# A change to a kernel

A Trainium2 kernel in raw Bass. Each change is traced through the code before it is run; then its result is given, and at the end why.

## The inputs

The reference program's inputs, by name, type and shape:

~~~text
L0_attn_x: float32 [2, 512, 256]
L0_attn_Wq: float32 [3, 256, 256]
L0_attn_Wk: float32 [3, 256, 256]
L0_attn_Wv: float32 [3, 256, 256]
L0_attn_fc_w: float32 [256, 256]
L0_attn_fc_b: float32 [256]
L0_ffn_W_up: float32 [1024, 256]
L0_ffn_W_gate: float32 [1024, 256]
L0_ffn_W_down: float32 [256, 1024]
L1_attn_W_Q: float32 [16, 256, 128]
L1_attn_W_K: float32 [16, 256, 128]
L1_attn_W_V: float32 [16, 256, 128]
L1_attn_W_O: float32 [16, 128, 256]
L1_attn_b_Q: float32 [16, 128]
L1_attn_b_K: float32 [16, 128]
L1_attn_b_V: float32 [16, 128]
L1_attn_b_O: float32 [256]
L1_ffn_weight: float32 [256, 256]
L1_ffn_bias: float32 [256]
~~~

## The kernel

This version passes the check below. Parts that the changes do not touch are left out, as marked.

~~~python
from contextlib import ExitStack
import concourse.bass as bass
from concourse import mybir
F32 = mybir.dt.float32
F32R = mybir.dt.float32r
BF16 = mybir.dt.bfloat16
ALU = mybir.AluOpType
ACT = mybir.ActivationFunctionType
AX = mybir.AxisListType
RADD = bass.bass_isa.ReduceOp.add
P = 128
D = 256
KD = D // P
HALVES = 2
SEQ = 512
CT = SEQ // P
TILES = HALVES * CT
EPS = 1e-5
H0 = 3
WARM = 8
DE = 1024
ECH = DE // P
FFN_STEPS = HALVES * ECH
QUAD = P // CT
V_GROUPS = 3
MOVED = 10
STORES = 16 * 2
LOADS = 16 * CT
H1 = 16
DH = 128
PAIRS = H1 // 2
WINDOWS = 2 * H1
QSCALE = float(1.0 / (DH ** 0.5))
MASKED = 1e30
HIGHEST = 3.0e38
W_COLS = KD * 2 * DH
PACK = 4 * W_COLS
BIASES = 6
QMAX = 127.0
QMIN = -128.0
ROUND = 1.5 * 2.0 ** 23
def build(nc, x, wq0, wk0, wv0, fcT, fcb, wupT, wgateT, wdownT, pack1, bias_all, bo1, qw, qb, out):
    ctx = ExitStack()
    with ctx:
        def sb(name, shape, dt=F32, where=ctx):
            return where.enter_context(nc.sbuf_tensor(name, shape, dt))
        def sem(name):
            return ctx.enter_context(nc.semaphore(name))
        X = sb("X", [P, TILES, D])
        XN = sb("XN", [P, CT, D])
# ... lines 51 to 111 left out
        BT = [sb(f"BT{i}", [P, MOVED, P], F32, memb) for i in range(2)]
        MV = [sb(f"MV{i}", [P, MOVED, P], F32, memb) for i in range(2)]
# ... lines 114 to 117 left out
        XQT = sb("XQT", [P, TILES, KD, P], BF16)
        OUT = sb("OUT", [P, TILES, D])
# ... lines 120 to 125 left out
        SM = sb("SM", [P, 2, SEQ])
        PR = sb("PR", [P, CT, SEQ])
# ... lines 128 to 130 left out
        SIL = sb("SIL", [P, 3, SEQ], F32, memf)
        HID = sb("HID", [P, 3, SEQ], F32, memf)
# ... lines 133 to 136 left out
        Z_lo = [sb(f"Z_lo{i}", [P, 2, SEQ], F32R) for i in range(2)]
        nmax1 = sb("nmax1", [P, CT])
        sum1 = sb("sum1", [P, CT])
        rec1 = sb("rec1", [P, CT])
        xam = sb("xam", [P, TILES])
        xs = sb("xs", [P, TILES])
        xinv = sb("xinv", [P, TILES])
        W_hi = [W_hi0, sb("W_hi1", [P, 3, KD, 2 * DH], F32R)]
        W_lo = [W_lo0, sb("W_lo1", [P, 3, KD, 2 * DH], F32R)]
        WO_hi = [WO_hi0, sb("WO_hi1", [P, 2, D], F32R)]
        WO_lo = [WO_lo0, sb("WO_lo1", [P, 2, D], F32R)]
        turned_dram = nc.dram_tensor("turned_dram", (2, P, MOVED, P), F32, kind="Internal").ap()
        bank = [ctx.enter_context(nc.psum_tensor(f"bank{i}", [P, 512], F32)) for i in range(8)]
        ld_x = [sem(f"ld_x{b}") for b in range(HALVES)]
        ld_qk0 = [sem(f"ld_qk0_{h}") for h in range(H0)]
        ld_v0 = [sem(f"ld_v0_{h}") for h in range(H0)]
        ld_fc, ld_bias, ld_qw = sem("ld_fc"), sem("ld_bias"), sem("ld_qw")
        warm_set = sem("warm_set")
        ld_w = [sem(f"ld_w{i}") for i in range(3)]
        ld_pack = [sem(f"ld_pack{i}") for i in range(4)]
        st_out = sem("st_out")
        table_set = sem("table_set")
        pool_step, consts, masks = sem("pool_step"), sem("consts"), sem("masks")
        ln_stats, ln_aggr, ln_var = sem("ln_stats"), sem("ln_aggr"), sem("ln_var")
        ln_rstd, ln_norm = sem("ln_rstd"), sem("ln_norm")
        xt_psum, xt_hi, xt_lo = sem("xt_psum"), sem("xt_hi"), sem("xt_lo")
        x_biased, x_added = sem("x_biased"), sem("x_added")
        qw_step, qw_diag = sem("qw_step"), sem("qw_diag")
        qw_psum, qw_done = sem("qw_psum"), sem("qw_done")
        pj0_psum, pj0_hi, pj0_done = sem("pj0_psum"), sem("pj0_hi"), sem("pj0_done")
        s0_psum, s0_max, s0_exp = sem("s0_psum"), sem("s0_max"), sem("s0_exp")
        e0_hi, e0_lo, r0 = sem("e0_hi"), sem("e0_lo"), sem("r0")
        o0_psum = sem("o0_psum")
        t_abs, t_sum, t_step, t_neg, t_ready = (sem(n) for n in ("t_abs", "t_sum", "t_step", "t_neg", "t_ready"))
        up_psum, gate_psum, silu_done, prod_done = (sem(n) for n in ("up_psum", "gate_psum", "silu_done", "prod_done"))
        hid_hi, hid_lo, down_done = sem("hid_hi"), sem("hid_lo"), sem("down_done")
        wa_hi, wa_dve, wa_pool = sem("wa_hi"), sem("wa_dve"), sem("wa_pool")
        wb_dve, wb_pool, bias_ready = sem("wb_dve"), sem("wb_pool"), sem("bias_ready")
        ld_bias1 = sem("ld_bias1")
        pj_psum, pj_hi, pj_lo = sem("pj_psum"), sem("pj_hi"), sem("pj_lo")
        s_psum, s_max, s_exp, s_rec, p_norm = (sem(n) for n in ("s_psum", "s_max", "s_exp", "s_rec", "p_norm"))
        t_psum, pt_hi, t_free = sem("t_psum"), sem("pt_hi"), sem("t_free")
        bt_done = sem("bt_done")
        stored = [sem(f"stored{i}") for i in range(2)]
        moved = [sem(f"moved{i}") for i in range(2)]
        mv_hi, mv_lo = sem("mv_hi"), sem("mv_lo")
        z_psum, z_hi, z_free = sem("z_psum"), sem("z_hi"), sem("z_free")
        o_psum, o_free = sem("o_psum"), sem("o_free")
        q_absmax, q_scale, q_inv, q_clip, q_round = (
            sem(n) for n in ("q_absmax", "q_scale", "q_inv", "q_clip", "q_round"))
        q_ready, qt_psum, qt_done, y_psum = (sem(n) for n in ("q_ready", "qt_psum", "qt_done", "y_psum"))
        y_scaled, y_weighted = sem("y_scaled"), sem("y_weighted")
        y_product = sem("y_product")
        y_done = sem("y_done")
        block = ctx.enter_context(nc.Block())
        def steps(text):
            return [(step[0], int(step[1])) for step in text.split()]
        FIRST_MOVED, LAST_MOVED = 0, WINDOWS - 7
        STEADY_PE = (steps("S0 Q0 S1 O0 S2 K1 S3 V2 B0"),
                     steps("S0 Q0 S1 O0 S2 K1 S3 V2 B0"))
        STEADY_ACT = (steps("C3 S0 C2 Q0 S1 C1 C0 S2 K1 S3 V2 B0"),
                      steps("C3 S0 C2 Q0 S1 C1 C0 S2 K1 S3 V2 B0"))
        STEADY_DVE = (steps("S0 U3 S1 Q0 S2 O0 G0 G1 G2 G3 R0 S3 K1 U0 U1 R1 U2 V2 B0"),
                      steps("S0 U3 S1 Q0 S2 O0 G0 G1 G2 G3 R0 S3 K1 U0 U1 R1 U2 V2 B0"))
        EVEN_PE = steps("T0 T1 S0 O0 T2 T3 S1 Q0 S2 O1 K1 A0 S3 V2")
        EVEN_ACT = steps("T0 T1 W2 S0 T2 T3 S1 Q0 S2 K1 A0 S3")
        EVEN_DVE = steps("T0 T1 S0 W2 O0 T2 T3 S1 Q0 S2 O1 R0 K1 S3 A0 R1")
        ODD_PE = steps("T0 T1 S0 Q0 T2 T3 S1 S2 K1 A0 S3 V2")
        ODD_ACT = steps("T0 T1 W2 S0 Q0 T2 T3 S1 S2 K1 A0 S3")
        PE_ORDER = {w: STEADY_PE[w % 2] for w in range(1, LAST_MOVED + 1)} | {
            0: steps("S0 S1 Q0 S2 K1 S3 V2"),
            WINDOWS - 6: steps("T0 T1 S0 O0 S1 T2 T3 Q0 S2 K1 B0 S3 V2 A0"),
            WINDOWS - 5: EVEN_PE,
            WINDOWS - 4: EVEN_PE,
            WINDOWS - 3: ODD_PE,
            WINDOWS - 2: steps("T0 T1 S0 S1 O0 S2 T2 T3 S3 O1"),
            WINDOWS - 1: steps("T0 T1 B0 T2 A0 T3 O0 A1 O1 I0 I1")}
        ACT_ORDER = {w: STEADY_ACT[w % 2] for w in range(1, LAST_MOVED + 1)} | {
            0: steps("W2 S0 S1 Q0 S2 K1 S3 V2"),
            WINDOWS - 6: steps("T0 T1 S0 C3 C2 C1 C0 S1 T2 Q0 S2 T3 K1 B0 S3 A0"),
            WINDOWS - 5: EVEN_ACT,
            WINDOWS - 4: EVEN_ACT,
            WINDOWS - 3: ODD_ACT,
            WINDOWS - 2: steps("T0 T1 S0 S1 T2 S2 T3 W2 S3"),
            WINDOWS - 1: steps("T0 T1 B0 T2 A0 T3 A1 X0 I0 I1")}
        DVE_ORDER = {w: STEADY_DVE[w % 2] for w in range(1, LAST_MOVED)} | {
            0: steps("U3 S0 W2 S1 Q0 S2 R0 S3 K1 U0 U1 R1 U2 V2"),
            LAST_MOVED: steps("S0 U3 S1 Q0 S2 O0 G0 G1 G2 G3 R0 S3 K1 R1 V2 B0"),
            WINDOWS - 6: steps("S0 T0 T1 O0 S1 G3 T2 Q0 S2 T3 R0 K1 B0 S3 R1 A0"),
            WINDOWS - 5: EVEN_DVE,
            WINDOWS - 4: steps("T0 T1 S0 W2 O0 T2 T3 S1 L0 Q0 S2 O1 L1 R0 K1 S3 A0 R1 L2"),
            WINDOWS - 3: steps("T0 T1 S0 W2 N0 Q0 T2 T3 S1 N1 S2 R0 K1 N2 S3 A0 R1 N3"),
            WINDOWS - 2: steps("T0 T1 S0 S1 X0 S2 T2 R0 T3 W2 S3 O0 R1 X1 X2 O1"),
            WINDOWS - 1: steps("T0 T1 B0 T2 A0 T3 X3 O0")}
        ORDERS = {"pe": PE_ORDER, "act": ACT_ORDER, "dve": DVE_ORDER}
        HALF_OF = [b for _ in range(PAIRS - 2) for b in range(HALVES)] + [0, 0, 1, 1]
        PAIR_OF = [p for p in range(PAIRS - 2) for _ in range(HALVES)] + [PAIRS - 2, PAIRS - 1] * 2
        FIRST_GROUP = [PAIR_OF.index(p) for p in range(PAIRS)]
        def place(w):
            return PAIR_OF[w // 2], HALF_OF[w // 2], w % 2
        def loads_v(w):
            return w % 2 == 0 and w // 2 + 1 in FIRST_GROUP[1:]
        def loads_k(w):
            return w % 2 == 1 and (w + 3) // 2 in FIRST_GROUP[1:]
        def loads_o(w):
            if w == WINDOWS - 6:
                return PAIRS - 1
            return PAIR_OF[(w + 1) // 2] if w % 2 == 1 and (w + 1) // 2 in FIRST_GROUP[1:PAIRS - 1] else 0
        def s_bank(w, c):
            return bank[2 + c] if by_dma(w) and by_dma(w - 1) else bank[2 + c % 2]
        def by_dma(w):
            return FIRST_MOVED <= w <= LAST_MOVED
        def moved_blocks(c):
            return slice((0, 1, 3, 6)[c], (1, 3, 6, MOVED)[c])
        def moved_windows(w):
            return max(0, min(w, LAST_MOVED + 1) - FIRST_MOVED)
        def turns(w):
            return CT * (w - moved_windows(w))
        def out_part(w, c):
            if w > LAST_MOVED + 2:
                return w // 2 - (w < WINDOWS - 1), c
            if w == LAST_MOVED + 2:
                return w // 2 - 1, c
            return (w - 3) // 2 if w % 2 else (w - 4) // 2, 1 - w % 2
        def window_work(engine, w):
            for kind, c in ORDERS[engine][w]:
                if w <= 2 and kind == "O":
                    continue
                yield kind, c
        LN_BANKS = {0: (0, 1), 1: (0, 1), 2: (0, 1), 3: (0, 1), 4: (0, 1), 5: (6, 7)}
        GF_USES = 2 * H0
        def y_use(s, j):
            return GF_USES + (j if s == 0 else 2 + 6 * (s - 1) + CT + j)
        def v_use(s, m):
            return GF_USES + 2 + 6 * s + m
        def pj0_bank(use):
            return bank[3 + use % 3]
        QUANTISED = ((0, CT), (CT, CT + 2), (CT + 2, TILES))
        Y_BANKS = (1, 0, 1, 0, 2, 1, 3, 0)
        def q_bank(t, n=1):
            k = (0, 1, 6, 4)[t // 2]
            return bank[k][:].bitcast(BF16)[:, t % 2 * D:(t % 2 + n) * D]
        GROUPS = ((0, CT), (CT, CT + 2), (CT + 2, TILES))
        def out_bank(g, r):
            last_groups = {WINDOWS // 2 - 2: 0, WINDOWS // 2 - 1: 5}
            return bank[last_groups.get(g, 7) if r == 1 else 7]
        def split_mm(pe, dst, a_hi, a_lo, b_hi, b_lo, first, last, share=False):
            pe.matmul(dst, a_hi, b_hi, start=first, stop=False, skip_group_check=share)
            pe.matmul(dst, a_hi, b_lo, start=False, stop=False, skip_group_check=share)
            return pe.matmul(dst, a_lo, b_hi, start=False, stop=last, skip_group_check=share)
        def half_cols(b, c=0, n=CT):
            return slice(b * SEQ + c * P, b * SEQ + (c + n) * P)
        @block.sync
        def _(sp):
            for h in range(H0):
                sp.dma_start(Wk_sb[:, KD * h:KD * (h + 1), :],
                             wk0[h].rearrange("(k p) e -> p k e", p=P)).then_inc(ld_qk0[h], 16)
            sp.dma_start(X[:, 0:CT, :], x[0].rearrange("(c p) d -> p c d", p=P)).then_inc(ld_x[0], 16)
            for h in range(H0):
                sp.dma_start(Wv_sb[:, KD * h:KD * (h + 1), :],
                             wv0[h].rearrange("(k p) e -> p k e", p=P)).then_inc(ld_v0[h], 16)
            sp.dma_start(X[:, CT:TILES, :], x[1].rearrange("(c p) d -> p c d", p=P)).then_inc(ld_x[1], 16)
            for dst, row in ((fcb_bc, fcb), (bo_bc, bo1), (qb_bc, qb)):
                sp.dma_start(dst[:], row.rearrange("(a d) -> a d", a=1).to_broadcast([P, D])).then_inc(ld_bias, 16)
            sp.dma_start(qw_sb[:], qw.rearrange("(k p) d -> p k d", p=P)).then_inc(ld_qw, 16)
            for i, w in enumerate((wupT, wgateT)):
                sp.dma_start(wraw[:, i, :].rearrange("p (k e) -> p k e", k=KD),
                             w.rearrange("(k p) e -> p k e", p=P)).then_inc(ld_w[i], 16)
            sp.dma_start(wraw[:, 2, :].rearrange("p (k d) -> p k d", k=ECH),
                         wdownT.rearrange("(k p) d -> p k d", p=P)).then_inc(ld_w[2], 16)
            def load_part(p, part):
                cols = slice(part * W_COLS, (part + 1) * W_COLS)
                sp.dma_start(stage[:, cols], pack1[p][:, cols]).then_inc(ld_pack[part], 16)
            for part in range(4):
                load_part(0, part)
            sp.dma_start(bias1[:].rearrange("p a b -> p (a b)"), bias_all[:, :]).then_inc(ld_bias1, 16)
            sp.wait_ge(wa_dve, 1)
            load_part(1, 0)
            sp.wait_ge(wa_pool, 2)
            load_part(1, 1)
            load_part(1, 2)
            sp.wait_ge(wb_pool, 1)
            load_part(1, 3)
            for w in range(FIRST_MOVED, LAST_MOVED + 1):
                if w >= FIRST_MOVED + 2:
                    sp.wait_ge(moved[w % 2], LOADS * ((w - FIRST_MOVED) // 2))
                for blocks, turned in ((slice(0, 6), 3), (slice(6, MOVED), 4)):
# ... lines 324 to 329 left out
                for j in range(CT):
                    sp.dma_start(MV[w % 2][j * QUAD:(j + 1) * QUAD, :, :].rearrange("r b (i c) -> r b i c", i=CT),
                                 turned_dram[w % 2].rearrange("(i r) b (j c) -> j r b i c", i=CT, j=CT)[j]
                                 ).then_inc(moved[w % 2], 16)
                q = PAIR_OF[(w + 3) // 2] if loads_k(w) else PAIRS
                if q < PAIRS - 1:
                    sp.wait_ge(wa_dve, q + 1)
                    load_part(q + 1, 0)
                q = PAIR_OF[w // 2 + 1] if loads_v(w) else PAIRS
                if q < PAIRS - 1:
                    sp.wait_ge(wa_pool, 2 * q + 2)
# ... lines 341 to 354 left out
        def _(pe):
            def layernorm_turn(k):
                b = k % 2
                b0, b1 = LN_BANKS[k]
                for c in range(CT):
                    pe.wait_ge(ln_norm, CT * k + c + 1)
                    for j, bk in enumerate((b0, b1)):
                        mm = pe.transpose(bank[bk][:, c * P:(c + 1) * P], XN[:, c, j * P:(j + 1) * P], ident[:])
                mm.then_inc(xt_psum, 1)
# ... lines 364 to 366 left out
            for g in range(GF_USES):
                h = g % H0
                if g < H0:
                    pe.wait_ge(ld_qk0[h], 32)
                else:
                    pe.wait_ge(ld_v0[h], 16)
                    pe.wait_ge(ld_fc, 16)
# ... lines 374 to 379 left out
                for e in range(KD):
                    for d in range(KD):
                        if g < H0:
                            lhs, rhs = Wq_sb[:, KD * h + d, e * P:(e + 1) * P], Wk_sb[:, KD * h + d, :]
                        else:
                            lhs, rhs = Wv_sb[:, KD * h + d, e * P:(e + 1) * P], fcT_sb[:, d, :]
                        mm = pe.matmul(dst[:, e * D:(e + 1) * D], lhs, rhs, start=(d == 0), stop=(d == KD - 1))
                mm.then_inc(pj0_psum, 1)
            def int8_weights():
                pe.wait_ge(qw_diag, 1)
                for j in range(KD):
                    mm = pe.matmul(bank[6][:, j * P:(j + 1) * P], ones[:], diag[:, j, :], start=True, stop=True)
                mm.then_inc(qw_psum, 1)
                pe.wait_ge(qw_diag, 2)
                turned = bank[7][:].bitcast(BF16)
                for o in range(KD):
                    for d in range(KD):
                        mm = pe.transpose(turned[:, d * D + o * P:d * D + (o + 1) * P],
                                          wq_b[:, o, d * P:(d + 1) * P], ident_b[:])
                mm.then_inc(qw_psum, 1)
            def project_y(s):
                b, h = divmod(s, H0)
                pe.wait_ge(xt_lo, 2 * (b + 1))
                for j in range(KD):
                    use = y_use(s, j)
                    pe.wait_ge(pj0_done, use - 2)
                    for k in range(KD):
                        mm = split_mm(pe, pj0_bank(use)[:], GF_hi[:, h, k, j * P:(j + 1) * P],
                                      GF_lo[:, h, k, j * P:(j + 1) * P], XT_hi[:, k, half_cols(b)],
                                      XT_lo[:, k, half_cols(b)], k == 0, k == KD - 1)
                    mm.then_inc(pj0_psum, 1)
            def scores0(s, m):
                b, h = divmod(s, H0)
                i = CT * s + m
                if i >= 3:
                    pe.wait_ge(s0_exp, i - 2)
                if i == 2 * CT:
                    pe.wait_ge(xt_lo, 4)
                for k in range(KD):
                    mm = split_mm(pe, bank[i % 3][:], XT_hi[:, k, half_cols(b, m, 1)], XT_lo[:, k, half_cols(b, m, 1)],
                                  Y_hi[:, k, :], Y_lo[:, k, :], k == 0, k == KD - 1)
                mm.then_inc(s0_psum, 1)
            def values0(s, m):
                b, h = divmod(s, H0)
                use = v_use(s, m)
                pe.wait_ge(pj0_done, use - 2)
                for k in range(KD):
                    mm = split_mm(pe, pj0_bank(use)[:, 0:D], XT_hi[:, k, half_cols(b, m, 1)],
                                  XT_lo[:, k, half_cols(b, m, 1)], GF_hi[:, H0 + h, k, :], GF_lo[:, H0 + h, k, :],
                                  k == 0, k == KD - 1)
                mm.then_inc(pj0_psum, 1)
# ... lines 431 to 446 left out
            for s in range(steps0):
# ... lines 448 to 460 left out
                if s + 1 < steps0:
                    project_y(s + 1)
                    if s == 1:
                        pe.wait_ge(s0_exp, 2 * CT)
                        layernorm_turn(1)
                else:
                    pe.wait_ge(s0_exp, CT * steps0)
                    layernorm_turn(2)
# ... lines 469 to 483 left out
            def down(q):
                b, e = divmod(q, ECH)
                pe.wait_ge(hid_lo, q + 1)
                if e == 0:
                    pe.wait_ge(x_added, CT * (HALVES + b))
                for c in range(CT):
                    dst = bank[6 + c // 2][:, (c % 2) * D:(c % 2 + 1) * D]
                    pe.matmul(dst, HID_hi[:, q % 3, c * P:(c + 1) * P], T_down[:, e, :],
                              start=(e == 0 and c % 2 == 0), stop=False, skip_group_check=True)
                    mm = pe.matmul(dst, HID_lo[:, q % 3, c * P:(c + 1) * P], T_down[:, e, :],
                                   start=False, stop=(e == ECH - 1), skip_group_check=True)
                mm.then_inc(down_done, 1)
# ... lines 496 to 504 left out
            def project_qk(w, which):
                p, b, h = place(w)
                if 3 * w + which >= 2:
                    pe.wait_ge(pj_lo, 3 * w + which - 1)
                for k in range(KD):
                    cols = slice(h * DH, (h + 1) * DH)
                    mm = split_mm(pe, bank[(3 * w + which) % 2][:], W_hi[p % 2][:, which, k, cols],
                                  W_lo[p % 2][:, which, k, cols], XT_hi[:, k, half_cols(b)],
                                  XT_lo[:, k, half_cols(b)], k == 0, k == KD - 1)
                mm.then_inc(pj_psum, 1)
            def project_v(w):
                p, b, part = place(w)
                pe.wait_ge(pj_lo, 3 * w + 1)
                for i in range(2):
                    c = 2 * part + i
                    for k in range(KD):
                        mm = split_mm(pe, bank[(3 * w + 2) % 2][:, i * 2 * DH:(i + 1) * 2 * DH],
                                      XT_hi[:, k, half_cols(b, c, 1)], XT_lo[:, k, half_cols(b, c, 1)],
                                      W_hi[p % 2][:, 2, k, :], W_lo[p % 2][:, 2, k, :], k == 0, k == KD - 1)
                mm.then_inc(pj_psum, 1)
            def scores(w, c):
# ... lines 526 to 528 left out
                if by_dma(w) and by_dma(w - 1):
                    pe.wait_ge(s_max, 4 * w + c - (3 if w > FIRST_MOVED + 1 else 1 if c < 2 else 2))
                elif not (w == 0 and c < 2):
                    pe.wait_ge(s_max, 4 * w + c - 1)
# ... lines 533 to 539 left out
            def turn(w, c):
                pe.wait_ge(p_norm, 4 * w + c + 1)
                if turns(w) > 0 or c > 1:
                    pe.wait_ge(t_free, turns(w) + c - 1)
                for j in range(c + 1):
                    mm = pe.transpose(bank[4 + c % 2][:, j * P:(j + 1) * P], PR[:, c, j * P:(j + 1) * P], ident[:])
                mm.then_inc(t_psum, 1)
            def attend(w):
                g, h = divmod(w, 2)
                if by_dma(w):
                    pe.wait_ge(mv_lo, CT * moved_windows(w + 1))
                else:
                    pe.wait_ge(t_free, turns(w + 1))
                pe.wait_ge(z_free, w + 1)
# ... lines 554 to 562 left out
            def attend_half(r):
                w = WINDOWS - 1
                g, h = divmod(w, 2)
                pe.wait_ge(t_free, turns(w) + 2 + 2 * r)
                for j in range(2 * r + 2):
                    cols = slice(max(2 * r, j) * P, 2 * (r + 1) * P)
                    v = (slice(None), CT * (g % V_GROUPS) + j, slice(h * DH, (h + 1) * DH))
                    mm = split_mm(pe, bank[2 + r][:, cols], V_hi[v], V_lo[v], PT_hi[w % 2][:, j, cols],
                                  PT_lo[w % 2][:, j, cols],
                                  j == 0, j == 2 * r + 1, share=True)
                mm.then_inc(z_psum, 1)
# ... lines 574 to 588 left out
            def int8_turn(t0, t1):
                for t in range(t0, t1):
                    pe.wait_ge(q_ready, t + 1)
                    for k in range(KD):
                        mm = pe.transpose(q_bank(t)[:, k * P:(k + 1) * P], XQ_b[:, t, k * P:(k + 1) * P], ident_b[:])
                    mm.then_inc(qt_psum, 1)
            def int8_product(t0, t1):
                for t in range(t0, t1):
                    pe.wait_ge(qt_done, CT if t < CT else t + 1)
                    if t >= 2:
                        pe.wait_ge(y_scaled, min(t - 1, CT))
                    for k in range(KD):
                        mm = pe.matmul(bank[Y_BANKS[t]][:, 0:D], XQT[:, t, k, :], wqT[:, k, :],
                                       start=(k == 0), stop=(k == KD - 1))
                    mm.then_inc(y_psum, 1)
            def window(w):
                p = PAIR_OF[w // 2]
                for kind, c in window_work("pe", w):
# ... lines 607 to 621 left out
                    elif kind in "QK":
                        q = PAIR_OF[w // 2 + 1]
                        if kind == "K":
                            pe.wait_ge(wa_pool, 2 * q + 1)
                        else:
                            pe.wait_ge(wa_dve, q + 1)
                        if kind == "Q" and w == 0:
# ... lines 629 to 657 left out
        def _(act):
# ... lines 659 to 662 left out
            def layernorm_hi(k):
                b = k % 2
                act.wait_ge(xt_psum, k + 1)
                for j, bk in enumerate(LN_BANKS[k]):
                    act.copy(XT_hi[:, j, half_cols(b)], bank[bk][:]).then_inc(xt_hi, 1)
            for g in range(GF_USES):
                act.wait_ge(pj0_psum, g + 1)
                act.mul(GF_hi[:, g, :, :].rearrange("p k e -> p (k e)"), pj0_bank(g)[:],
                        1.0 / D ** 0.5 if g < H0 else 1.0 / H0).then_inc(pj0_hi, 1)
                if g == H0 + 1:
                    layernorm_hi(0)
            def y_hi(s):
                for j in range(KD):
                    use = y_use(s, j)
                    act.wait_ge(pj0_psum, use + 1)
                    act.copy(Y_hi[:, j, :], pj0_bank(use)[:]).then_inc(pj0_hi, 1)
            y_hi(0)
            for s in range(HALVES * H0):
                def exp0(m):
                    i = CT * s + m
                    act.wait_ge(s0_max, i + 1)
                    if s > 0:
                        act.wait_ge(e0_lo, CT * (s - 1) + m + 1)
                    act.activation(E0[:, m, :], bank[i % 3][:], ACT.Exp, bias=nmax0[:, m:m + 1], scale=1.0,
                                   accum_out=sum0[:, m:m + 1]).then_inc(s0_exp, 1)
                def e_hi(m):
                    act.wait_ge(s0_exp, CT * s + m + 1)
                    act.copy(E0_hi[:, m, :], E0[:, m, :]).then_inc(e0_hi, 1)
                def v_hi(m):
                    use = v_use(s, m)
                    act.wait_ge(pj0_psum, use + 1)
                    act.wait_ge(r0, CT * s + m + 1)
                    act.activation(V0_hi[:, m, :], pj0_bank(use)[:, 0:D], ACT.Copy,
                                   scale=rec0[:, m:m + 1]).then_inc(pj0_hi, 1)
# ... lines 697 to 718 left out
            def silu(q):
                act.wait_ge(up_psum, q + 1)
                if q >= 3:
                    act.wait_ge(prod_done, q - 2)
                act.activation(SIL[:, q % 3, :], bank[2 + q % 2][:], ACT.Silu, scale=tscale[:, 0:1]).then_inc(silu_done, 1)
            def hidden_hi(q):
                act.wait_ge(prod_done, q + 1)
                if q >= 3:
                    act.wait_ge(down_done, q - 2)
                act.copy(HID_hi[:, q % 3, :], HID[:, q % 3, :]).then_inc(hid_hi, 1)
# ... lines 729 to 743 left out
            def project_hi(w, which):
                p, b, h = place(w)
                act.wait_ge(pj_psum, 3 * w + which + 1)
                src = bank[(3 * w + which) % 2][:]
                if which == 2:
                    t0 = CT * (w // 2 % V_GROUPS) + 2 * h
                    ins = act.copy(V_hi[:, t0:t0 + 2, :].rearrange("p t e -> p (t e)"), src)
                else:
                    dst = (Q_hi, K_hi)[which][:, w % 2, :]
                    ins = act.activation(dst, src, ACT.Identity, bias=bias1[:, p, 2 * which + h:2 * which + h + 1],
                                         scale=1.0)
                ins.then_inc(pj_hi, 1)
            def exp1(w, c):
                act.wait_ge(s_max, 4 * w + c + 1)
                act.activation(PR[:, c, 0:(c + 1) * P], SM[:, c % 2, 0:(c + 1) * P], ACT.Exp,
                               bias=nmax1[:, c:c + 1], scale=-1.0, accum_out=sum1[:, c:c + 1]).then_inc(s_exp, 1)
            def probs_hi(w, c):
                act.wait_ge(t_psum, turns(w) + c + 1)
                act.copy(PT_hi[w % 2][:, 0:c + 1, c * P:(c + 1) * P],
                         bank[4 + c % 2][:, 0:(c + 1) * P].rearrange("p (j q) -> p j q", q=P)).then_inc(pt_hi, 1)
            def moved_hi(w, c):
                if c == CT - 1:
                    act.wait_ge(moved[w % 2], LOADS * ((w - FIRST_MOVED) // 2 + 1))
                act.copy(PT_hi[w % 2][:, 0:c + 1, c * P:(c + 1) * P], MV[w % 2][:, moved_blocks(c), :]).then_inc(mv_hi, 1)
            def z_high(w):
                p, b, h = place(w)
                g = w // 2
                act.wait_ge(z_psum, w + 1)
                act.activation(Z_hi[g % 2][:, h, :], bank[6][:], ACT.Identity, bias=bias1[:, p, 4 + h:5 + h],
                               scale=1.0).then_inc(z_hi, 1)
            def z_high_half(r):
                p, b, h = place(WINDOWS - 1)
                g = WINDOWS // 2 - 1
                cols = slice(2 * r * P, 2 * (r + 1) * P)
                act.wait_ge(z_psum, WINDOWS + r)
                act.activation(Z_hi[g % 2][:, h, cols], bank[2 + r][:, cols], ACT.Identity, bias=bias1[:, p, 4 + h:5 + h],
                               scale=1.0).then_inc(z_hi, 1)
            def quantised(g):
                t0, t1 = QUANTISED[g]
                act.wait_ge(q_round, g + 1)
                for t in range(t0, t1, 2):
                    act.activation(XQ_b[:, t:t + 2, :], XQ2[:, t % CT:t % CT + 2, :], ACT.Copy, bias=-ROUND,
                                   scale=1.0).then_inc(q_ready, 2)
            def int8_turned(g):
                for t in range(*QUANTISED[g], 2):
                    act.wait_ge(qt_psum, t + 2)
                    act.copy(XQT[:, t:t + 2, :, :].rearrange("p t k n -> p (t k n)"), q_bank(t, 2)).then_inc(qt_done, 2)
# ... lines 791 to 799 left out
            def scale_tokens():
                act.wait_ge(q_scale, 1)
                for t in range(CT):
                    act.wait_ge(y_psum, t + 1)
                    act.activation(OUT[:, t, :], bank[Y_BANKS[t]][:, 0:D], ACT.Copy,
                                   scale=xs[:, t:t + 1]).then_inc(y_scaled, 1)
# ... lines 806 to 838 left out
        def _(pool):
# ... lines 840 to 850 left out
            def rstd(k, c0=0, c1=CT):
                pool.wait_ge(ln_var, k + 1 + (c0 > 0))
                pool.tensor_tensor(ln_rs[:, c0:c1], ln_ve[:, c0:c1], neg_half[:, c0:c1], ALU.pow).then_inc(ln_rstd, 1)
            def add_bias(k, bias, c0=0, c1=CT):
                b = k % 2
                pool.wait_ge(ln_norm, CT * k + c1)
                for c in range(c0, c1):
                    t = CT * b + c
                    pool.tensor_tensor(X[:, t, :], X[:, t, :], bias[:], ALU.add).then_inc(x_biased, 1)
# ... lines 860 to 873 left out
            def split_a(p, i):
                pool.wait_ge(wa_hi, 3 * p + i + 1)
                pool.tensor_tensor(W_lo[p % 2][:, i, :, :].rearrange("p k e -> p (k e)"),
                                   stage[:, i * W_COLS:(i + 1) * W_COLS],
                                   W_hi[p % 2][:, i, :, :].rearrange("p k e -> p (k e)"), ALU.subtract).then_inc(wa_pool, 1)
            def split_b(p):
                pool.wait_ge(wb_dve, p + 1)
                pool.tensor_tensor(WO_lo[p % 2][:].rearrange("p h o -> p (h o)"), stage[:, 3 * W_COLS:4 * W_COLS],
                                   WO_hi[p % 2][:].rearrange("p h o -> p (h o)"), ALU.subtract).then_inc(wb_pool, 1)
# ... lines 883 to 896 left out
            def normalise(w, part):
                pool.wait_ge(s_rec, 2 * w + part + 1)
                if part == 0:
                    pool.tensor_tensor(PR[:, 0, 0:P], PR[:, 0, 0:P], rec1[:, 0:1].to_broadcast([P, P]),
                                       ALU.mult).then_inc(p_norm, 1)
                    for c in range(1, CT - 1):
                        pool.tensor_scalar(PR[:, c, 0:(c + 1) * P], PR[:, c, 0:(c + 1) * P], rec1[:, c:c + 1], 1.0,
                                           ALU.mult, ALU.mult).then_inc(p_norm, 1)
                else:
                    pool.tensor_tensor(PR[:, CT - 1, 0:P], PR[:, CT - 1, 0:P],
                                       rec1[:, CT - 1:CT].to_broadcast([P, P]), ALU.mult)
                    pool.tensor_scalar(PR[:, CT - 1, P:SEQ], PR[:, CT - 1, P:SEQ], rec1[:, CT - 1:CT], 1.0,
                                       ALU.mult, ALU.mult).then_inc(p_norm, 1)
            def moved_low(w):
                for c in reversed(range(CT)):
                    pool.wait_ge(mv_hi, CT * moved_windows(w) + CT - c)
                    pool.tensor_tensor(PT_lo[w % 2][:, 0:c + 1, c * P:(c + 1) * P], MV[w % 2][:, moved_blocks(c), :],
                                       PT_hi[w % 2][:, 0:c + 1, c * P:(c + 1) * P], ALU.subtract).then_inc(mv_lo, 1)
# ... lines 915 to 943 left out
        def _(dve):
            def ln_statistics(k, c0=0, c1=CT):
                b = k % 2
                for c in range(c0, c1):
                    dve.bn_stats(ln_st[:, c, :], X[:, CT * b + c, :]).then_inc(ln_stats, 1)
            def ln_variance(k, c0=0, c1=CT):
                dve.wait_ge(ln_stats, CT * k + c1)
                for c in range(c0, c1):
                    dve.bn_aggr(ln_mv[:, c, :], ln_st[:, c, :]).then_inc(ln_aggr, 1)
                dve.wait_ge(ln_aggr, CT * k + c1)
                dve.tensor_scalar(ln_ve[:, c0:c1], ln_mv[:, c0:c1, 1], EPS, None, ALU.add).then_inc(ln_var, 1)
            def ln_normalise(k, c0=0, c1=CT, part=0):
                b = k % 2
                dve.wait_ge(ln_rstd, k + 1 + part)
                for c in range(c0, c1):
                    dve.tensor_scalar(XN[:, c, :], X[:, CT * b + c, :], ln_mv[:, c, 0:1], ln_rs[:, c:c + 1],
                                      ALU.subtract, ALU.mult).then_inc(ln_norm, 1)
            def layernorm_lo(k, signals=(xt_lo, xt_lo)):
                b = k % 2
                for j, bk in enumerate(LN_BANKS[k]):
                    dve.wait_ge(xt_hi, 2 * k + j + 1)
                    dve.tensor_tensor(XT_lo[:, j, half_cols(b)], bank[bk][:], XT_hi[:, j, half_cols(b)],
                                      ALU.subtract).then_inc(signals[j], 1)
            def int8_weights(step):
# ... lines 968 to 983 left out
                elif step == 3:
# ... lines 985 to 987 left out
                    dve.tensor_scalar(wq_b[:], qw_sb[:], ROUND, None, ALU.subtract).then_inc(qw_diag, 1)
                else:
                    dve.wait_ge(qw_psum, 1)
                    dve.tensor_copy(ws_bc[:], bank[6][:, 0:D]).then_inc(qw_done, 1)
# ... lines 992 to 995 left out
            for g in range(GF_USES):
                dve.wait_ge(pj0_hi, g + 1)
                dve.scalar_tensor_tensor(GF_lo[:, g, :, :].rearrange("p k e -> p (k e)"), pj0_bank(g)[:],
                                         1.0 / D ** 0.5 if g < H0 else 1.0 / H0,
                                         GF_hi[:, g, :, :].rearrange("p k e -> p (k e)"),
                                         ALU.mult, ALU.subtract).then_inc(pj0_done, 1)
# ... lines 1002 to 1014 left out
            def y_low(s):
                for j in range(KD):
                    use = y_use(s, j)
                    acts[0] += 1
                    dve.wait_ge(pj0_hi, acts[0])
                    dve.tensor_tensor(Y_lo[:, j, :], pj0_bank(use)[:], Y_hi[:, j, :],
                                      ALU.subtract).then_inc(pj0_done, 1)
            def max0(s, m):
                i = CT * s + m
                dve.wait_ge(s0_psum, i + 1)
                dve.tensor_reduce(nmax0[:, m:m + 1], bank[i % 3][:], AX.X, ALU.max, negate=True).then_inc(s0_max, 1)
            def after_exp0(s, m):
                i = CT * s + m
                dve.wait_ge(s0_exp, i + 1)
                dve.reciprocal(rec0[:, m:m + 1], sum0[:, m:m + 1]).then_inc(r0, 1)
            def v_low(s, m):
                use = v_use(s, m)
                acts[0] += 1
                dve.wait_ge(pj0_hi, acts[0])
                dve.scalar_tensor_tensor(V0_lo[:, m, :], pj0_bank(use)[:, 0:D], rec0[:, m:m + 1], V0_hi[:, m, :],
                                         ALU.mult, ALU.subtract).then_inc(pj0_done, 1)
            def ternary_abs(i):
                dve.wait_ge(ld_w[i], 16)
                dve.tensor_reduce(w_abs[:, i:i + 1], wraw[:, i, :], AX.X, ALU.add,
                                  apply_absolute_value=True).then_inc(t_abs, 1)
            def ternary_scales():
                dve.wait_ge(t_sum, 1)
                dve.tensor_scalar(tscale[:], w_sum[:], 1.0 / (DE * D), 1e-8, ALU.mult, ALU.add).then_inc(t_step, 1)
                dve.wait_ge(t_step, 1)
                dve.tensor_scalar(thalf[:], tscale[:], 0.5, None, ALU.mult)
                dve.tensor_scalar(tnhalf[:], tscale[:], -0.5, None, ALU.mult)
                dve.tensor_scalar(gdscale[:], tscale[:, 1:2], tscale[:, 2:3], None, ALU.mult).then_inc(t_step, 1)
            def ternary(i, dst):
                dve.wait_ge(t_step, 2)
                if i > 0:
                    dve.wait_ge(t_ready, i)
                dve.tensor_scalar(tneg[:], wraw[:, i, :], tnhalf[:, i:i + 1], None, ALU.is_lt).then_inc(t_neg, 1)
                dve.wait_ge(t_neg, i + 1)
                dve.scalar_tensor_tensor(dst, wraw[:, i, :], thalf[:, i:i + 1], tneg[:], ALU.is_gt,
                                         ALU.subtract).then_inc(t_ready, 1)
            def add_half(b, stage_no, scalar=None):
                if stage_no == 0:
                    dve.wait_ge(x_biased, CT * (b + 1))
                for c in range(CT):
                    t = CT * b + c
                    src = bank[6 + c // 2][:, (c % 2) * D:(c % 2 + 1) * D]
                    if scalar is None:
                        dve.tensor_tensor(X[:, t, :], src, X[:, t, :], ALU.add).then_inc(x_added, 1)
                    else:
                        dve.scalar_tensor_tensor(X[:, t, :], src, scalar, X[:, t, :], ALU.mult,
                                                 ALU.add).then_inc(x_added, 1)
                dve.wait_ge(x_added, CT * (HALVES * stage_no + b + 1))
# ... lines 1067 to 1121 left out
            def load_a(p, part):
                raw = stage[:, part * W_COLS:(part + 1) * W_COLS]
                high = W_hi[p % 2][:, part, :, :].rearrange("p k e -> p (k e)")
                low = W_lo[p % 2][:, part, :, :].rearrange("p k e -> p (k e)")
                dve.wait_ge(ld_pack[part], 16 * p + 16)
                if part == 0:
                    dve.tensor_scalar(high, raw, -QSCALE, None, ALU.mult).then_inc(wa_hi, 1)
                    dve.wait_ge(wa_hi, 3 * p + 1)
                    dve.scalar_tensor_tensor(low, raw, -QSCALE, high, ALU.mult, ALU.subtract).then_inc(wa_dve, 1)
                else:
                    dve.tensor_copy(high, raw).then_inc(wa_hi, 1)
            def scale_bias():
                dve.wait_ge(ld_bias1, 16)
                dve.tensor_scalar(bias1[:, :, 0:2], bias1[:, :, 0:2], -QSCALE, None, ALU.mult).then_inc(bias_ready, 1)
            def load_b(p):
                dve.wait_ge(ld_pack[3], 16 * p + 16)
                dve.tensor_copy(WO_hi[p % 2][:].rearrange("p h o -> p (h o)"),
                                stage[:, 3 * W_COLS:4 * W_COLS]).then_inc(wb_dve, 1)
# ... lines 1140 to 1174 left out
            def project_lo(w, which):
# ... lines 1176 to 1178 left out
                if which == 2:
                    t0 = CT * (w // 2 % V_GROUPS) + 2 * h
                    low, high = (v[:, t0:t0 + 2, :].rearrange("p t e -> p (t e)") for v in (V_lo, V_hi))
                    ins = dve.tensor_tensor(low, src, high, ALU.subtract)
                else:
                    hi, lo = ((Q_hi, Q_lo), (K_hi, K_lo))[which]
                    ins = dve.scalar_tensor_tensor(lo[:, w % 2, :], src, bias1[:, p, 2 * which + h:2 * which + h + 1],
                                                   hi[:, w % 2, :], ALU.add, ALU.subtract)
                ins.then_inc(pj_lo, 1)
            def max1(w, c):
                dve.wait_ge(masks, 1)
                dve.wait_ge(s_psum, 4 * w + c + 1)
                if not (isinstance(w, int) and w == 0 and c < 2):
                    dve.wait_ge(s_exp, 4 * w + c - 1)
                n = (c + 1) * P
                dve.tensor_tensor_reduce(SM[:, c % 2, 0:n], s_bank(w, c)[:, 0:n], causal[:, SEQ - n:SEQ], 1.0,
                                         HIGHEST, ALU.add, ALU.min, nmax1[:, c:c + 1]).then_inc(s_max, 1)
            def recip1(w, part):
                c0, c1 = ((0, CT - 1), (CT - 1, CT))[part]
                dve.wait_ge(s_exp, 4 * w + c1)
                dve.reciprocal(rec1[:, c0:c1], sum1[:, c0:c1]).then_inc(s_rec, 1)
            def probs_lo(w, c):
                dve.wait_ge(pt_hi, turns(w) + c + 1)
                dve.tensor_tensor(PT_lo[w % 2][:, 0:c + 1, c * P:(c + 1) * P],
                                  bank[4 + c % 2][:, 0:(c + 1) * P].rearrange("p (j q) -> p j q", q=P),
                                  PT_hi[w % 2][:, 0:c + 1, c * P:(c + 1) * P], ALU.subtract).then_inc(t_free, 1)
            def turn_blocks(w, c):
                dve.wait_ge(p_norm, 4 * w + c + 1)
                if c == 0 and w >= FIRST_MOVED + 2:
                    dve.wait_ge(stored[w % 2], STORES * ((w - FIRST_MOVED) // 2))
                dve.transpose(BT[w % 2][:, moved_blocks(c), :],
                              PR[:, c, 0:(c + 1) * P].rearrange("p (j q) -> p j q", q=P)).then_inc(bt_done, 1)
            def z_low(w):
                p, b, h = place(w)
                g = w // 2
                dve.wait_ge(z_hi, w + 1)
                dve.scalar_tensor_tensor(Z_lo[g % 2][:, h, :], bank[6][:], bias1[:, p, 4 + h:5 + h], Z_hi[g % 2][:, h, :], ALU.add,
                                         ALU.subtract).then_inc(z_free, 1)
            def z_low_half(r):
                p, b, h = place(WINDOWS - 1)
                g = WINDOWS // 2 - 1
                cols = slice(2 * r * P, 2 * (r + 1) * P)
                dve.wait_ge(z_hi, WINDOWS + r)
                dve.scalar_tensor_tensor(Z_lo[g % 2][:, h, cols], bank[2 + r][:, cols], bias1[:, p, 4 + h:5 + h],
                                         Z_hi[g % 2][:, h, cols], ALU.add, ALU.subtract).then_inc(z_free, 1)
            def add_out(g, r):
                dve.wait_ge(o_psum, 2 * g + r + 1)
                rows = X[:, CT * HALF_OF[g] + 2 * r:CT * HALF_OF[g] + 2 * r + 2, :].rearrange("p t d -> p (t d)")
                dve.tensor_tensor(rows, out_bank(g, r)[:], rows, ALU.add).then_inc(o_free, 1)
            project_lo(0, 0)
            project_lo(0, 1)
            dve.wait_ge(down_done, FFN_STEPS)
            add_half(1, 1, gdscale[:, 0:1])
            max1(0, 0)
            max1(0, 1)
            project_lo(0, 2)
            ln_statistics(5)
            ln_variance(5)
            project_lo(1, 0)
            max1(0, 2)
            dve.wait_ge(xt_psum, 5)
            ln_normalise(5)
            project_lo(1, 1)
            recip1(0, 0)
            max1(0, 3)
            recip1(0, 1)
            for c in range(CT - 1):
                turn_blocks(0, c)
            def token_absmax(g):
                t0, t1 = GROUPS[g]
                dve.wait_ge(ln_norm, CT * 6 + t1)
                dve.tensor_reduce(xam[:, t0:t1], XN[:, t0 % CT:t0 % CT + t1 - t0, :], AX.X, ALU.max,
                                  apply_absolute_value=True).then_inc(q_absmax, 1)
            def token_scale(g):
                t0, t1 = GROUPS[g]
                dve.wait_ge(q_absmax, g + 1)
                dve.tensor_scalar(xs[:, t0:t1], xam[:, t0:t1], 1.0 / QMAX, 1e-12, ALU.mult, ALU.max).then_inc(q_scale, 1)
            def token_inverse(g):
                t0, t1 = GROUPS[g]
                dve.wait_ge(q_scale, g + 1)
                dve.reciprocal(xinv[:, t0:t1], xs[:, t0:t1]).then_inc(q_inv, 1)
            def clip_above(g):
                dve.wait_ge(q_inv, g + 1)
                if g == 1:
                    dve.wait_ge(q_round, 1)
                for t in range(*GROUPS[g]):
                    c = t % CT
                    last = dve.tensor_scalar(XQ1[:, c, :], XN[:, c, :], xinv[:, t:t + 1], QMAX, ALU.mult, ALU.min)
                last.then_inc(q_clip, 1)
            def clip_below(g):
                t0, t1 = GROUPS[g]
                c = slice(t0 % CT, t0 % CT + t1 - t0)
                dve.wait_ge(q_clip, g + 1)
                if g == 1:
                    dve.wait_ge(q_ready, CT)
                dve.tensor_scalar(XQ2[:, c, :], XQ1[:, c, :], QMIN, ROUND, ALU.max, ALU.add).then_inc(q_round, 1)
            def dequantise(g):
                for t in range(*GROUPS[g]):
                    dve.wait_ge(y_psum, t + 1)
                    dve.scalar_tensor_tensor(OUT[:, t, :], bank[Y_BANKS[t]][:, 0:D], xs[:, t:t + 1], ws_bc[:],
                                             ALU.mult, ALU.mult).then_inc(y_product, 1)
            def finish(g):
                for t in range(*GROUPS[g]):
                    dve.wait_ge(*((y_weighted, t + 1) if t < CT else (y_product, t + 1 - CT)))
                    dve.wait_ge(x_biased, 2 * TILES + t + 1)
                    dve.tensor_tensor(OUT[:, t, :], OUT[:, t, :], X[:, t, :], ALU.add).then_inc(y_done, 1)
            b0_quantise = (token_absmax, token_scale, token_inverse, clip_above, clip_below)
            def window(w):
                for kind, c in window_work("dve", w):
                    if kind == "T":
                        probs_lo(w, c)
                    elif kind == "S":
                        max1(w + 1, c)
                        if c == 1 and w == 0:
                            load_b(0)
                    elif kind == "R":
                        recip1(w + 1, c)
                    elif kind == "U":
                        turn_blocks(w + 1 if c < CT - 1 else w, c)
                    elif kind == "A" and w < WINDOWS - 1:
                        z_low(w)
                    elif kind == "A":
                        z_low_half(c)
                    elif kind == "B":
                        z_low(w - 1)
                    elif kind == "O":
                        if w == 3:
                            dve.wait_ge(x_biased, 2 * TILES)
                        add_out(*out_part(w, c))
                    elif kind in "QKV":
                        project_lo(w + 2, c)
                    elif kind == "W":
                        if w == 0:
                            layernorm_lo(5, (z_free, o_free))
                        project_lo(w + 1, c)
                    elif kind == "L" and c < 2:
                        dve.wait_ge(o_free, WINDOWS - 4 + c)
                        ln_statistics(6, 2 * c, 2 * c + 2)
                    elif kind == "L":
                        ln_variance(6)
                    elif kind == "N":
                        ln_normalise(6, c, c + 1)
                    elif kind == "G" and c < 3 and loads_k(w):
                        load_a(PAIR_OF[(w + 3) // 2], c)
                    elif kind == "G" and c == 3 and loads_o(w):
                        load_b(loads_o(w))
                    elif kind == "X":
                        b0_quantise[c](0)
            for w in range(WINDOWS):
                window(w)
            last_group = WINDOWS // 2 - 1
            dve.wait_ge(o_free, WINDOWS)
            ln_statistics(7, 0, 2)
            ln_variance(7, 0, 2)
            z_low_half(1)
            clip_below(0)
            ln_normalise(7, 0, 2)
            token_absmax(1)
            add_out(last_group, 1)
            token_scale(1)
            dve.wait_ge(o_free, WINDOWS + 1)
            ln_statistics(7, 2, CT)
            token_inverse(1)
            ln_variance(7, 2, CT)
            clip_above(1)
            ln_normalise(7, 2, CT, 1)
            clip_below(1)
            token_absmax(2)
            token_scale(2)
            token_inverse(2)
            clip_above(2)
            clip_below(2)
            finish(0)
            for g in (1, 2):
                dequantise(g)
                finish(g)
def kernel(**inputs):
    import numpy as np
    import concourse.bacc as bacc
    from concourse.bass_utils import run_bass_kernel_spmd
    def arr(name):
        return np.ascontiguousarray(inputs[name])
    def by_pair(w):
        w = w.reshape(PAIRS, 2, KD, P, DH).transpose(0, 3, 2, 1, 4)
        return w.reshape(PAIRS, P, W_COLS)
    wo = arr("L1_attn_W_O").reshape(PAIRS, 2, DH, D).transpose(0, 2, 1, 3).reshape(PAIRS, P, W_COLS)
# ... lines 1365 to 1378 left out
    aps = [nc.dram_tensor(n, a.shape, mybir.dt.from_np(a.dtype), kind="ExternalInput").ap() for n, a in arrays.items()]
    out = nc.dram_tensor("out", (HALVES, SEQ, D), F32, kind="ExternalOutput").ap()
# ... lines 1381 to 1383 left out
~~~

## The check

Each version is built for the chip and then run in the instruction-level simulator with its race detector on. The run must end, and the outputs must be finite and agree with the reference within bounds. A version can fail by a data race, a semaphore race, a deadlock, NaN or inf, wrong values, a read of memory that it has not written, or a refusal by the build. The simulator fills memory that was never written with NaN and refuses most reads of bytes that still belong to an earlier tile.

## Change 1, to the kernel above

~~~diff
--- before.py
+++ after.py
@@ -194,10 +194,10 @@
         FIRST_MOVED, LAST_MOVED = 0, WINDOWS - 7
         STEADY_PE = (steps("S0 Q0 S1 O0 S2 K1 S3 V2 B0"),
                      steps("S0 Q0 S1 O0 S2 K1 S3 V2 B0"))
-        STEADY_ACT = (steps("C3 S0 C2 Q0 S1 C1 C0 S2 K1 S3 V2 B0"),
-                      steps("C3 S0 C2 Q0 S1 C1 C0 S2 K1 S3 V2 B0"))
-        STEADY_DVE = (steps("S0 U3 S1 Q0 S2 O0 G0 G1 G2 G3 R0 S3 K1 U0 U1 R1 U2 V2 B0"),
-                      steps("S0 U3 S1 Q0 S2 O0 G0 G1 G2 G3 R0 S3 K1 U0 U1 R1 U2 V2 B0"))
+        STEADY_ACT = (steps("S0 C3 C2 Q0 S1 C1 C0 S2 K1 S3 V2 B0"),
+                      steps("S0 C3 C2 Q0 S1 C1 C0 S2 K1 S3 V2 B0"))
+        STEADY_DVE = (steps("S0 Z0 U2 U3 W2 S1 Q0 S2 O0 G0 G1 G2 G3 R0 S3 K1 U0 U1 R1"),
+                      steps("S0 Z0 U2 U3 W2 S1 Q0 S2 O0 G0 G1 G2 G3 R0 S3 K1 U0 U1 R1"))
         EVEN_PE = steps("T0 T1 S0 O0 T2 T3 S1 Q0 S2 O1 K1 A0 S3 V2")
         EVEN_ACT = steps("T0 T1 W2 S0 T2 T3 S1 Q0 S2 K1 A0 S3")
         EVEN_DVE = steps("T0 T1 S0 W2 O0 T2 T3 S1 Q0 S2 O1 R0 K1 S3 A0 R1")
@@ -220,9 +220,9 @@
             WINDOWS - 2: steps("T0 T1 S0 S1 T2 S2 T3 W2 S3"),
             WINDOWS - 1: steps("T0 T1 B0 T2 A0 T3 A1 X0 I0 I1")}
         DVE_ORDER = {w: STEADY_DVE[w % 2] for w in range(1, LAST_MOVED)} | {
-            0: steps("U3 S0 W2 S1 Q0 S2 R0 S3 K1 U0 U1 R1 U2 V2"),
-            LAST_MOVED: steps("S0 U3 S1 Q0 S2 O0 G0 G1 G2 G3 R0 S3 K1 R1 V2 B0"),
-            WINDOWS - 6: steps("S0 T0 T1 O0 S1 G3 T2 Q0 S2 T3 R0 K1 B0 S3 R1 A0"),
+            0: steps("U2 U3 S0 W2 S1 Q0 S2 R0 S3 K1 U0 U1 R1"),
+            LAST_MOVED: steps("S0 Z0 U3 W2 S1 Q0 S2 O0 G0 G1 G2 G3 R0 S3 K1 R1"),
+            WINDOWS - 6: steps("S0 Z0 W2 T0 T1 O0 S1 G3 T2 Q0 S2 T3 R0 K1 B0 S3 R1 A0"),
             WINDOWS - 5: EVEN_DVE,
             WINDOWS - 4: steps("T0 T1 S0 W2 O0 T2 T3 S1 L0 Q0 S2 O1 L1 R0 K1 S3 A0 R1 L2"),
             WINDOWS - 3: steps("T0 T1 S0 W2 N0 Q0 T2 T3 S1 N1 S2 R0 K1 N2 S3 A0 R1 N3"),
@@ -260,7 +260,7 @@
             return (w - 3) // 2 if w % 2 else (w - 4) // 2, 1 - w % 2
         def window_work(engine, w):
             for kind, c in ORDERS[engine][w]:
-                if w <= 2 and kind == "O":
+                if w <= 2 and kind == "O" or w < 2 and kind == "Z":
                     continue
                 yield kind, c
         LN_BANKS = {0: (0, 1), 1: (0, 1), 2: (0, 1), 3: (0, 1), 4: (0, 1), 5: (6, 7)}
@@ -1242,8 +1242,8 @@
             recip1(0, 0)
             max1(0, 3)
             recip1(0, 1)
-            for c in range(CT - 1):
-                turn_blocks(0, c)
+            turn_blocks(0, 0)
+            turn_blocks(0, 1)
             def token_absmax(g):
                 t0, t1 = GROUPS[g]
                 dve.wait_ge(ln_norm, CT * 6 + t1)
@@ -1294,13 +1294,15 @@
                     elif kind == "R":
                         recip1(w + 1, c)
                     elif kind == "U":
-                        turn_blocks(w + 1 if c < CT - 1 else w, c)
+                        turn_blocks(w + 1 if c < 2 else w, c)
                     elif kind == "A" and w < WINDOWS - 1:
                         z_low(w)
                     elif kind == "A":
                         z_low_half(c)
                     elif kind == "B":
                         z_low(w - 1)
+                    elif kind == "Z":
+                        z_low(w - 2)
                     elif kind == "O":
                         if w == 3:
                             dve.wait_ge(x_biased, 2 * TILES)
~~~

### Trace

1. Hunks in order.
 - `STEADY_ACT`: `S0` now precedes `C3`. This touches PR, `PT_hi`, MV, `moved` and `s_exp`.
 - `STEADY_DVE`: the closing `U2`, `V2` and `B0` go. `Z0 U2` is added before `U3`, and `W2` after it. This touches `Z_lo`, bank 6, `z_free`, BT, `bt_done`, `V_lo`, banks 0/1 and `pj_lo`.
 - `DVE_ORDER`: window 0, LAST_MOVED (32 - 7 = 25) and WINDOWS - 6 (26) are rewritten.
 - `window_work`: `Z` is skipped for w < 2.
 - Preamble: `turn_blocks(0, 2)` is dropped, leaving blocks 0 and 1.
 - `U`: the window is w+1 only for c < 2, and w otherwise.
 - New kind `Z`: `z_low(w - 2)`.

2. ACT order. Does `exp1(w+1, 0)` before `moved_hi(w-1, 3)` break anything? `exp1` writes PR[:, 0] after `act.wait_ge(s_max, 4 * w + c + 1)`, here 4(w+1)+1. DVE raises that count in window w's `S0`. The reader of the old PR[:, 0], `turn_blocks(w, 0)`, ran in DVE window w-1 at `U0`, earlier on a queue that the Trainium skill (PSUM page) calls strict FIFO. `moved_hi` touches only MV and `PT_hi`, so the swap shares no buffer. For a cycle, DVE `S1` needs `s_exp` 4(w+1), met by the previous window's exponentials. `C3` needs `moved` for w-1, fed by transposes of w-1, which sit in DVE window w-1 or earlier. No cycle arises in a steady window.

3. `V2` to `W2`. The old window w ran `project_lo(w + 2, 2)`; the new window w+1 runs `project_lo(w + 1, c)` with its own w, the same argument.
 - Window 0: `W2` gives project_lo(1, 2), then `Q0` and `K1` give (2, 0) and (2, 1).
 - Window 1: `W2` gives (2, 2).
 - Window 12: (13, 2), then (14, 0) and (14, 1).
 - Window 25: (26, 2). Window 26: (27, 2). Window 27, through `EVEN_DVE`: (28, 2).

 Each index occurs once and in order. PE `Q0` in window w waits for `pj_lo` 3(w+2)-1 = 3w+5, reached by the preceding `K1`. PE `K1` waits for 3w+6, reached by this window's `W2`, which stands before DVE `S1`. It needs `pj_hi` from ACT `V2` of window w-1. There is no cycle. The interior of `project_lo` is partly left out.

4. V values. Attend of window 2g runs in PE window 2g+1 at `B0` and needs the V low parts through project_lo(2g+1, 2), now in DVE window 2g. `attend` waits for `z_free` 2g+1, raised by z_low(2g-1) at `Z0` of window 2g+1, behind that `W2` on the DVE queue. The order holds.

5. `B0` to `Z0`. Old `B0` in window w was z_low(w-1); new `Z0` in w+1 is z_low(w-1). Window 2 gives z_low(0), window 12 gives z_low(10), window 25 gives z_low(23). Window 26 gives z_low(24) at `Z0` and z_low(25) at `B0`. Skipping w < 2 loses none, since old window 1 held z_low(0). In `attend(w-1)`, `pe.wait_ge(z_free, w + 1)` becomes w. The count comes from the one increment of `layernorm_lo(5, (z_free, o_free))` plus z_low(0..w-2), and z_low(w-2) is `Z0` of the same window. It depends on `z_hi` from ACT window w-1, so no loop closes. PE `O0` in odd w takes group (w-3)//2, whose last window is w-2. DVE does `Z0` ahead of `S1` and its own `O0`, so progress continues; the waits of `project_out` are left out.

6. `U2` in steady windows. Does `exp1(w+1, 2)` overwrite PR[:, 2] before `turn_blocks(w, 2)` reads it? The exponential waits for `s_max` 4(w+1)+3, from `S2` of window w. `U2` is earlier on DVE in that window. The read itself waits for `p_norm` 4w+3, produced after `recip1(w, 0)` from window w-1's `R0`. `rec1` is rewritten only at window w's `R0` and `R1`, after `U2` and `U3` have waited for `p_norm` 4w+3 and 4w+4. PR and `rec1` are safe. BT[w % 2] is protected by the `stored` wait at c == 0, still first of the four.

7. Inventory of `turn_blocks`, because the steady position of c = 2 moved across a window edge.
 - Window 0: the preamble gives (0,0) and (0,1); `U2 U3` give (0,2) and (0,3); `U0 U1` give (1,0) and (1,1).
 - Window 1: `U2 U3` give (1,2) and (1,3), then (2,0) and (2,1).
 - Window 12: (12,2), (12,3), (13,0), (13,1).
 - Window 24, the last steady one: (24,2), (24,3), (25,0), (25,1).
 - Window 25: `steps("S0 Z0 U3 W2 S1 Q0 S2 O0 G0 G1 G2 G3 R0 S3 K1 R1")` has `U3` alone, giving (25,3).

 Where is (25,2)? Before the change, window 24's `U2` issued it, since c < CT - 1 meant w+1. Now `U2` in window 24 means (24,2). Window 26 has no `U`. The call for (25,2) exists nowhere.

8. Consequence. `by_dma(25)` is true, because the test is `w <= LAST_MOVED`. `bt_done` rises by one per `turn_blocks` and nowhere else in the printed DVE code. Windows 0 to 24 give 100 and window 25 gives 3, a total of 103 against 104 before. The sync loop runs to LAST_MOVED with `for blocks, turned in ((slice(0, 6), 3), (slice(6, MOVED), 4))`. Its body is left out, but the pairs name three and then four finished transposes per window, fitting thresholds 4·25+3 = 103 and 4·25+4 = 104. On that reading the first store passes after (25,3) and would carry stale BT[1] blocks 3 to 5 from window 23. The second wait needs 104 and is never met.

9. Following the stop: the sync queue does not issue the last MV loads, so `moved[1]` stays at 12 × 64 = 768. ACT window 26 reaches `C3`, `moved_hi(25, 3)`, which waits for LOADS × 13 = 832 and stays there. The pool's `moved_low(25)` lacks `mv_hi`, `attend(25)` lacks `mv_lo`, and DVE `B0` in window 26 (z_low(25)) waits for `z_hi` for ever.

10. Could an earlier race come first? MV[w % 2] is reloaded for window w after the `U3` of w. `Z0` (z_low(w-2)) precedes both `U2` and `U3`, hence follows attend(w-2) and `mv_lo` of w-2. The readers of the old MV are therefore finished. `PT_hi` reuse is ordered by ACT's `B0` of window w-1, `z_high(w-2)`, whose `z_psum` count implies attend(w-3) has ended. Nothing else fails before window 26.

11. Weighing. The only fault found is the missing (25,2), present on every schedule. If the unseen sync wait counts `bt_done` as its pairs suggest, the run stops in window 26. Stale blocks giving wrong values would be the outcome only if that count were not demanded. Deadlock is the forecast.

Verdict before the run: it deadlocks (chance of passing: 3 in 100).

### Result

The version deadlocked.

~~~text
DeadlockException: Deadlock detected!
simulate(): machine quiescent with 31 timeline(s) still parked — deadlock:
  core 0 I-3665: parked on SemWait { wait: SyncWait { sync_type: semaphore, id: 184, ant_name: Some("mv_lo"), wait_mode: sem_ge_imm, wait_value: Some(104), wait_reg: None }, receive_overhead_ns: 12 }
  core 0 I-396: parked on SemWait { wait: SyncWait { sync_type: semaphore, id: 178, ant_name: Some("bt_done"), wait_mode: sem_ge_imm, wait_value: Some(104), wait_reg: None }, receive_overhead_ns: 0 }
  core 0 I-5118: parked on SemWait { wait: SyncWait { sync_type: semaphore, id: 182, ant_name: Some("moved1"), wait_mode: sem_ge_imm, wait_value: Some(832), wait_reg: None }, receive_overhead_ns: 8 }
[cut]
~~~

## Trying a fix

Step 7 found it: the `LAST_MOVED` order lacks `U2`, so block (25, 2) is never turned. The message agrees: `bt_done` 104, `moved1` 832 and `mv_lo` 104 stay unmet. The repair needs that one call, before `S2` lets `PR[:, 2]` be overwritten.

~~~diff
--- before.py
+++ after.py
@@ -222,5 +222,5 @@
         DVE_ORDER = {w: STEADY_DVE[w % 2] for w in range(1, LAST_MOVED)} | {
             0: steps("U2 U3 S0 W2 S1 Q0 S2 R0 S3 K1 U0 U1 R1"),
-            LAST_MOVED: steps("S0 Z0 U3 W2 S1 Q0 S2 O0 G0 G1 G2 G3 R0 S3 K1 R1"),
+            LAST_MOVED: steps("S0 Z0 U2 U3 W2 S1 Q0 S2 O0 G0 G1 G2 G3 R0 S3 K1 R1"),
             WINDOWS - 6: steps("S0 Z0 W2 T0 T1 O0 S1 G3 T2 Q0 S2 T3 R0 K1 B0 S3 R1 A0"),
             WINDOWS - 5: EVEN_DVE,
~~~

`U2` before `U3` brings `bt_done` to 104 with the four blocks of window 25 in order. It waits for `p_norm` 103, which follows `R0` of window 24, and precedes the `S2` that releases the next exponential into `PR[:, 2]`. No space is added. Window 26 then takes z_low(24) and z_low(25) at `Z0` and `B0`, so `z_free` keeps its count. The remaining risk is a race in the moved steps that the stop hid, which looks small. Chance of passing: 91 in 100.

The patched version passed the check.

The run confirms that the 104th `bt_done` increment is what the sync queue lacked and that window 26 then drains; it does not show what the first store of window 25 waits for, and the patched version was not run on a chip. The patch cures the fault. It gives up nothing of the change, since the steady windows already issue `U2 U3` in that order. No other printed list lacks a block.

## Why change 1 failed

The rule comes from the code and the message: a threshold above the total of its increments is never met. Before the change `c < CT - 1` made window 24's `U2` mean (25, 2), which is why `U3` alone sufficed in the list of `LAST_MOVED`. The same counts would hang a chip; not run.

The trace in hindsight. Step 7 decided it, and step 8 counted the total. Step 9 has one false statement, "DVE `B0` in window 26 (z_low(25)) waits for `z_hi` for ever". DVE does not reach `B0`: `T2` stands before it, and `probs_lo(26, 2)` needs `pt_hi` 0 + 2 + 1 = 3, while ACT, stopped at `C3`, has issued only `T0` and `T1`, giving 2. Step 8 rested on left-out sync lines and said so. The first result settles the wait at 104 and step 9's 832. The first store's threshold of 103, and hence its stale blocks, stays likely. The pass of the patched version bears out that the missing call was the only fault the check finds.

To carry over. When a step letter is remapped to another window in a software-pipelined order table, list every (window, block) call through the special last windows and compare the semaphore total with the last threshold waited for.
